# A change to a kernel

A Trainium2 kernel in raw Bass. Each change is traced through the code before it is run; then its result is given, and at the end why.

## The inputs

From the reference program:

~~~python
kernel_name = 'mk_adj_preln_d2_adj_512_ac8174'
_drawn_inputs = setup_inputs
def setup_inputs(seed: int = 0):
    np.random.seed(seed)
    _w = jnp.asarray
    def _rec_inputs():
        import jax
        import jax.numpy as jnp
        _gk = jax.random.key(seed)
        x = -0.0002928 + 1 * jax.random.normal(jax.random.fold_in(_gk, 1), (3327, 512), jnp.float32)
        _a = jax.random.bernoulli(jax.random.fold_in(_gk, 2), 0.00961827, (3327, 3327))
        _a = jnp.logical_or(_a, jnp.eye(3327, dtype=bool))
        _af = _a.astype(jnp.float32)
        adj = _af
        return x, adj
    x, adj = _rec_inputs()
    def _L0_gnn_setup():
        import jax, jax.numpy as jnp
        import numpy as np
        N = 8192
        F_IN = 512
        F_OUT = 512
        DENSITY = 0.01
        key = jax.random.key(seed)
        k_x, k_adj, k_w, k_b = jax.random.split(key, 4)
        input_features = jax.random.normal(k_x, (N, F_IN), dtype=jnp.float32)
        adj = (jax.random.uniform(k_adj, (N, N)) < DENSITY).astype(jnp.float32)
        idx = jnp.arange(N)
        adj = adj.at[idx, idx].set(1.0)
        W = jax.random.normal(k_w, (F_IN, F_OUT), dtype=jnp.float32) / np.sqrt(F_IN)
        b = jax.random.normal(k_b, (F_OUT,), dtype=jnp.float32) * 0.01
        return {'input_features': input_features, 'adj': adj, 'W': W, 'b': b}
    _L0_gnn_all = _L0_gnn_setup()
    _L0_gnn_in = {k: v for k, v in _L0_gnn_all.items() if k in ('W', 'b', )}
    del _L0_gnn_all
    def _L1_gnn_setup():
        import jax, jax.numpy as jnp
        import numpy as np
        N_HEADS = 4
        N_HIDDEN = 512
        SLOPE = 0.01
        NEG = -1000000000.0
        key = jax.random.key(seed)
        k1, k2, k3, k4 = jax.random.split(key, 4)
        N, F_IN = (8192, 512)
        h = jax.random.normal(k1, (N, F_IN), dtype=jnp.float32)
        W = jax.random.normal(k2, (F_IN, N_HIDDEN * N_HEADS), dtype=jnp.float32) * 0.05
        a = jax.random.normal(k3, (N_HEADS, 2 * N_HIDDEN, 1), dtype=jnp.float32) * 0.05
        adj_mat = jnp.where(jax.random.uniform(k4, (N, N)) < 0.01, 0.0, NEG).astype(jnp.float32)
        return {'h': h, 'adj_mat': adj_mat, 'W': W, 'a': a}
    _L1_gnn_all = _L1_gnn_setup()
    _L1_gnn_in = {k: v for k, v in _L1_gnn_all.items() if k in ('W', 'a', )}
    del _L1_gnn_all
    return {
        "x": x,
        "adj": adj,
        "L0_gnn_W": _L0_gnn_in["W"],
        "L0_gnn_b": _L0_gnn_in["b"],
        "L1_gnn_W": _L1_gnn_in["W"],
        "L1_gnn_a": _L1_gnn_in["a"],
    }
def setup_inputs(seed=0):
    import zlib
    import numpy as np
    out = dict(_drawn_inputs(seed))
    spreads = {}
    factors = {'L0_gnn_b': 6.089, 'L1_gnn_a': 5.031}
    for name, (base, spread) in spreads.items():
        noise = np.random.default_rng([zlib.crc32(name.encode()), seed]).standard_normal(out[name].shape)
        drawn = base * np.exp(spread * noise) if base else spread * noise
        out[name] = jnp.asarray(drawn.astype(out[name].dtype))
    for name, factor in factors.items():
        out[name] = (out[name] * factor).astype(out[name].dtype)
    return out
~~~

## The kernel

This version passes the check below. Parts that the changes do not touch are left out, as marked.

~~~python
import math
from contextlib import ExitStack
import concourse.bass as bass
from concourse import mybir
F32 = mybir.dt.float32
F16 = mybir.dt.float16
ALU = mybir.AluOpType
ACT = mybir.ActivationFunctionType
AX_X = mybir.AxisListType.X
RMAX = bass.bass_isa.ReduceOp.max
N = 3327
P = 128
NT = (N + P - 1) // P
NP = NT * P
# ... lines 15 to 17 left out
KT = D // P
H = 4
PAIRS = NT // 2
BW = 512
NB = (NP + BW - 1) // BW
FULL = NP // BW
LASTW = NP - FULL * BW
IT = BW // P
EPS = 1e-5
SLOPE = 0.01
HS = 2.0 ** 11
PS = 2.0 ** 15
ZS = 2.0 ** -27
WS = 2.0 ** 15
# ... lines 32 to 34 left out
COEF = RS / (ZS * HS * WS * H)
TINY = 1e-30
ADJ_RING = 4
# ... lines 38 to 42 left out
HL_RING = 3
def width(b):
    return BW if not isinstance(b, int) or b < FULL else LASTW
def gnn_kernel(nc, x, adjT, W0, b0, W1, a1, out):
    x1_dram = nc.dram_tensor("x1_dram", (NP, D), F32, kind="Internal").ap()
    max_dram = nc.dram_tensor("max_dram", (NP,), F32, kind="Internal").ap()
    c_dram = nc.dram_tensor("c_dram", (H, NP), F32, kind="Internal").ap()
    x_t = x.rearrange("(t p) d -> p t d", p=P)
    x1_t = x1_dram.rearrange("(t p) d -> p t d", p=P)
    adj_t = adjT.rearrange("(t p) i -> p t i", p=P)
    with ExitStack() as ctx:
        def sb(name, size, dt):
            return ctx.enter_context(nc.sbuf_tensor(name, [P, size], dt))
        def sem(name):
            return ctx.enter_context(nc.semaphore(name))
# ... lines 58 to 63 left out
        hl_reg = sb("hl_reg", HL_RING * 4 * BW, F16)
        ao_reg = sb("ao_reg", 8 * BW, F32)
        row_reg = sb("row_reg", BW, F32)
        h16 = h_reg[:].rearrange("p (t s d) -> p t s d", t=NT, s=2)
        xs = h_reg[:].bitcast(F32).rearrange("p (t d) -> p t d", t=NT)
# ... lines 69 to 72 left out
        w16 = w_reg[:].rearrange("p (k h s n) -> p k h s n", k=KT, h=H, s=2)
# ... lines 74 to 76 left out
        w_again = z32.rearrange("p (h n) -> p h n", h=H)
# ... lines 78 to 85 left out
        x_ring = adj_ring
        t16 = t_reg[:].bitcast(F16).rearrange("p (r u i) -> p r u i", r=6, u=2)
        l16 = hl_reg[:].rearrange("p (r u i) -> p r u i", r=6, u=2)
        row16 = row_reg[:].bitcast(F16).rearrange("p (u i) -> p u i", u=2)
        late16 = h_reg[:, 2 * 20 * D:2 * 24 * D].rearrange("p (r u i) -> p r u i", r=A_MORE, u=2)
        a_ring = ([t16[:, r] for r in range(6)] + [l16[:, r] for r in range(4)] + [row16]
                  + [late16[:, r] for r in range(A_MORE)])
# ... lines 93 to 98 stand in the diff
        c_bc = ring_reg[:, 0:H * BW].rearrange("p (h i) -> p h i", h=H)
        z16 = z_reg[:].rearrange("p (s k i) -> p s k i", s=2, k=KT)
        t_ring = t_reg[:].rearrange("p (s u d) -> p s u d", s=3, u=2)
        hl_ring = hl_reg[:].rearrange("p (r s u i) -> p r s u i", r=HL_RING, s=2, u=2)
        p_acc = ao_reg[:, 0:4 * BW].rearrange("p (a u i) -> p a u i", a=2, u=2)
# ... lines 104 to 106 left out
        ident = sb("ident", P, F32)
# ... lines 108 to 110 left out
        invalid = sb("invalid", 1, F32)
# ... lines 112 to 119 left out
        rs = sb("rs", NT, F32)
        nb = sb("nb", NT, F32)
# ... lines 122 to 130 stand in the diff
        w0sc = sb("w0sc", 1, F32)
        w0coef = sb("w0coef", 1, F32)
        degp = sb("degp", NT * NB, F32)
        deg = sb("deg", NT, F32)
        rdeg = sb("rdeg", NT, F32)
# ... lines 136 to 140 left out
        qq = ao_reg[:, NP + NT * 3 * H:NP + NT * 4 * H]
        lk = ao_reg[:, NP + NT * 4 * H:NP + NT * 5 * H]
        rows_mx = sb("rows_mx", NT, F32)
# ... lines 144 to 149 stand in the diff
        bst3 = bst[:].rearrange("p (t c) -> p t c", c=6)
        wa3 = wa[:].rearrange("p (k r) -> p k r", k=KT)
        degp3 = degp[:].rearrange("p (t b) -> p t b", b=NB)
        dn3 = dn.rearrange("p (h t) -> p h t", h=H)
        qq3 = qq.rearrange("p (h t) -> p h t", h=H)
        lk3 = lk.rearrange("p (h t) -> p h t", h=H)
        ev4 = ev.rearrange("p (q h t) -> p q h t", q=2, h=H)
        vv4 = vv[:].rearrange("p (q h t) -> p q h t", q=3, h=H)
        cc3 = rows_c[:].rearrange("p (h t) -> p h t", h=H)
# ... lines 159 to 166 stand in the diff
        dve_step = sem("dve_step")
        steps = [0]
        def link(dve, ins):
            steps[0] += 1
            ins.then_inc(dve_step, 1)
            dve.wait_ge(dve_step, steps[0])
        def ln_variances(dve, t0, t1, written, n_written, count, n_count):
            dve.wait_ge(written, n_written)
            for t in range(t0, t1):
                nc.vector.bn_aggr(mv3[:, t], bst3[:, t]).then_inc(count, 1)
            dve.wait_ge(count, n_count)
            nc.vector.tensor_scalar(ve[:, t0:t1], mv3[:, t0:t1, 1], EPS, None, ALU.add).then_inc(s_var, 1)
        def ln_scalars(dve, t0, t1, group):
            c = slice(t0, t1)
            dve.wait_ge(s_sqrt, group + 1)
            link(dve, nc.vector.reciprocal(y0[:, c], sd[:, c]))
            link(dve, nc.vector.tensor_tensor(y1[:, c], y0[:, c], y0[:, c], ALU.mult))
            link(dve, nc.vector.tensor_tensor(y1[:, c], y1[:, c], ve[:, c], ALU.mult))
            link(dve, nc.vector.tensor_scalar(y1[:, c], y1[:, c], -0.5, 1.5, ALU.mult, ALU.add))
            link(dve, nc.vector.scalar_tensor_tensor(out=rs[:, c], in0=y1[:, c], scalar=HS, in1=y0[:, c],
                                                     op0=ALU.mult, op1=ALU.mult))
            nc.vector.scalar_tensor_tensor(out=nb[:, c], in0=mv3[:, c, 0], scalar=-1.0, in1=rs[:, c],
                                           op0=ALU.mult, op1=ALU.mult).then_inc(s_ln, 1)
        def ln_sqrt(act, t0, t1, group):
            act.wait_ge(s_var, group + 1)
            nc.scalar.activation(sd[:, t0:t1], ve[:, t0:t1], ACT.Sqrt).then_inc(s_sqrt, 1)
        order = [FULL] + list(range(FULL))
        NA = NB * PAIRS
        LAST0 = NA - PAIRS
        groups0 = [(0, 2), (2, 4), (4, 8), (8, 14), (14, 20), (20, NT)]
        BIAS_PE = 12
        L0 = order[-1] * IT
        groups1 = [(t, t + IT) for t in range(0, L0, IT)] + [(FULL * IT, NT), (L0, L0 + 2),
                                                             (L0 + 2, L0 + 3), (L0 + 3, L0 + 4)]
        groups_mx = [(t, min(t + IT, NT)) for t in range(0, NT, IT)]
# ... lines 202 to 207 stand in the diff
            return stats_at(groups0[c][1] - 1)
        def tiles_of(c):
            return sum(t1 - t0 for t0, t1 in groups1[:c])
        def o_count(n):
            return sum(width(b) // P for b in order[:n])
# ... lines 213 to 222 left out
        def acc0(n, it):
            if n % 2 == 0:
                return z_ps[:, it]
            return o_ps[:, it] if it < 3 else c_ps[:]
# ... lines 227 to 252 left out
        mx_fold = sem("mx_fold")
        a_ready = sem("a_ready")
        a_pe = sem("a_pe")
        a_act = sem("a_act")
        o_ready = sem("o_ready")
        o_sb = sem("o_sb")
# ... lines 259 to 262 left out
        s_wmx = sem("s_wmx")
        s_wmax = sem("s_wmax")
        s_wsc = sem("s_wsc")
# ... lines 266 to 271 stand in the diff
        x1_out = [sem(f"x1_out{s}") for s in range(ADJ_RING)]
        mt_ps = sem("mt_ps")
        mt_red = sem("mt_red")
        st1_ready = sem("st1_ready")
        st1_split = sem("st1_split")
        hi1_done = sem("hi1_done")
        tr_ps = sem("tr_ps")
        tr_sb = sem("tr_sb")
        sd_ps = sem("sd_ps")
# ... lines 281 to 286 left out
        s_vv = sem("s_vv")
# ... lines 288 to 294 left out
        s_cexp = sem("s_cexp")
# ... lines 296 to 302 left out
        def load_c(sp, b, h):
            W = width(b)
            sp.dma_start(c_bc[:, h, 0:W], c_dram[h, bass.ds(b * BW, W)].partition_broadcast(P)
                         ).then_inc(c_in[h], 16)
        def load_max(sp, b):
            W = width(b)
            sp.dma_start(max_bc[:, 0:W], max_dram[bass.ds(b * BW, W)].partition_broadcast(P)).then_inc(mb_in, 16)
        def load_e(sp, b, p):
            W = width(b)
            sp.dma_start(e_blk[:, bass.ds(p * 2, 2), 0:W],
                         adj_t[:, bass.ds(p * 2, 2), bass.ds(b * BW, W)]).then_inc(e_in[p], 16)
        def load_x1(sp, b):
            n = width(b) // P
            sp.dma_start(out_acc[:, 0:n], x1_t[:, bass.ds(b * IT, n), :]).then_inc(x1_in, 16)
        LOAD0 = PAIRS + 3
# ... lines 318 to 333 stand in the diff
        e_ready = sem("e_ready")
# ... lines 335 to 378 left out
        def exp_e(act, b, p):
            W = width(b)
# ... lines 381 to 383 left out
        def subtract_max(dve, b, p):
            W = width(b)
# ... lines 386 to 644 left out
        def layer2_tensor(pe):
# ... lines 646 to 673 left out
            def project(b, h):
                W = width(b)
# ... lines 676 to 700 left out
            for u in range(2):
# ... lines 702 to 705 left out
                for k in range(KT):
                    for n, (hs, ps) in enumerate(((0, 0), (0, 1), (1, 0))):
# ... lines 708 to 713 stand in the diff
            blocks(pe, body)
        with nc.Block() as block:
            @block.sync
            def _(sp):
                def load_x(c):
                    t0, t1 = groups0[c]
                    sp.dma_start(xs[:, t0:t1], x_t[:, t0:t1, :]).then_inc(x_in[c], 16)
                def load_adj(g):
                    n, p = divmod(g, PAIRS)
                    W = width(order[n])
# ... lines 724 to 738 left out
                load_w0(3)
# ... lines 740 to 746 stand in the diff
                            if k == 0:
# ... lines 748 to 752 left out
                    for k in range(KT):
                        if g == RELOAD0 + SPLIT_STEP * k:
                            if k == 0:
                                sp.wait_ge(s_wsc, 1)
# ... lines 757 to 782 stand in the diff
                load_max(sp, 0)
# ... lines 784 to 795 stand in the diff
                load_x1(sp, 0)
                layer2_sync(sp)
            @block.gpsimd
            def _(pool):
                nc.gpsimd.memset(ident[:], 0.0).then_inc(s_ident0, 1)
# ... lines 801 to 809 left out
                nc.gpsimd.memset(ones_m, 1.0).then_inc(s_const, 1)
# ... lines 811 to 817 stand in the diff
                pool.wait_ge(s_lib, 1)
                nc.gpsimd.tensor_tensor(warm[:], ones32[:], ones32[:], ALU.add)
                layer2_gpsimd(pool)
            @block.vector
            def _(dve):
                def awork(g):
                    n, p = divmod(g, PAIRS)
                    b, s = order[n], g % ADJ_RING
                    W = width(b)
# ... lines 827 to 844 left out
                def w1_chunk(n):
# ... lines 846 to 850 left out
                    nc.vector.tensor_reduce(wmx[:, n:n + 1], w_raw[:, k, h], AX_X, ALU.max,
                                            apply_absolute_value=True).then_inc(s_wred, 1)
                    for r in (2 * h, 2 * h + 1):
                        link(dve, nc.vector.tensor_tensor_reduce(
                            out=wa_junk, in0=w_raw[:, k, h], in1=a_bc[:, r], scale=1.0, scalar=0.0,
# ... lines 856 to 873 stand in the diff
                    dve.wait_ge(w0_in[k], 16)
                    nc.vector.tensor_reduce(w0m[:, k:k + 1], w0_raw[:, k * D:(k + 1) * D], AX_X, ALU.max,
                                            apply_absolute_value=True).then_inc(s_w0red, 1)
                def b0_maximum():
                    dve.wait_ge(b0_in, 16)
                    nc.vector.tensor_reduce(w0m[:, KT:KT + 1], b0_bc, AX_X, ALU.max,
                                            apply_absolute_value=True).then_inc(s_w0red, 1)
# ... lines 881 to 916 left out
                def hidden_sum(t):
# ... lines 918 to 921 left out
                    ins = nc.vector.scalar_tensor_tensor(out=h, in0=o_ps[:, 2] if t % 2 == 0 else c_ps[:], scalar=SH,
# ... lines 923 to 936 left out
                def reduce_max(c, i, bank):
                    t0, t1 = groups_mx[c]
                    dve.wait_ge(mt_ps, i + 1)
                    nc.vector.tensor_reduce(rows_mx[:, t0:t1],
                                            bank[:, 0:(t1 - t0) * P].rearrange("p (t i) -> p t i", i=P),
                                            AX_X, ALU.max).then_inc(mt_red, 1)
# ... lines 943 to 968 left out
                for i in range(2, NT + 6):
# ... lines 970 to 983 left out
                    for c in range(2, NG0):
                        if i == group_at(c):
                            variances0(c)
                    if i == 6:
# ... lines 988 to 993 stand in the diff
                    c, odd = divmod(g - CHUNK0, 2)
# ... lines 995 to 1000 left out
                    for k in range(KT):
                        if g == RELOAD0 + SPLIT_STEP * k + 3:
# ... lines 1003 to 1065 stand in the diff
                nc.vector.tensor_tensor(dn3, sd4[:, :, 1], dh, ALU.subtract).then_inc(s_dn, 1)
                link(dve, nc.vector.tensor_tensor(qq3, sd4[:, :, 0], dh, ALU.add))
                link(dve, nc.vector.scalar_tensor_tensor(out=lk3, in0=qq3, scalar=SLOPE, in1=qq3,
                                                         op0=ALU.mult, op1=ALU.max))
                nc.vector.scalar_tensor_tensor(out=cc3, in0=qq3, scalar=SLOPE, in1=lk3,
                                               op0=ALU.mult, op1=ALU.subtract).then_inc(s_carg, 1)
                dve.wait_ge(s_vv, 2)
                nc.vector.tensor_scalar(vv4[:, 2], ev4[:, 0], -PS, None, ALU.mult).then_inc(s_vvp, 1)
# ... lines 1074 to 1078 left out
            def _(act):
# ... lines 1080 to 1101 left out
                def degrees(g):
                    n, p = divmod(g, PAIRS)
                    W = width(order[n])
# ... lines 1105 to 1111 left out
                def evacuate(n):
# ... lines 1113 to 1115 left out
                    for it in range(last + 1):
                        if it < last:
                            act.wait_ge(o_ready, before + it + 1)
                        else:
                            act.wait_ge(a_pe, (n + 1) * PAIRS)
# ... lines 1121 to 1127 stand in the diff
                                         scale=w0sc[:]).then_inc(s_w0hi, 1)
# ... lines 1129 to 1138 left out
                nc.scalar.activation(b0_16, b0_bc, ACT.Copy, scale=w0sc[:]).then_inc(s_b0hi, 1)
                for i in range(3, NT + 5):
# ... lines 1141 to 1145 left out
                        relu0(i)
# ... lines 1147 to 1154 stand in the diff
                    n, p = divmod(g, PAIRS)
                    if p == PAIRS - 1 and n >= 1:
# ... lines 1157 to 1220 stand in the diff
                    act.wait_ge(cr_ps, 1)
                    nc.scalar.activation(c_st[0:H * NT], o_ps[0:H * NT, 0, 0:P], ACT.Copy).then_inc(cr_sb, 1)
                layer2_scalar(act, c_first, c_rows, high1_one)
            @block.tensor
            def _(pe):
# ... lines 1226 to 1265 left out
                def pair(g):
# ... lines 1267 to 1274 left out
                    for it in range(its):
# ... lines 1276 to 1282 left out
                        elif p == PAIRS - 1:
                            mm.then_inc(o_ready, 1)
                def transpose_max(c, bank):
                    t0, t1 = groups_mx[c]
                    for t in range(t0, t1):
                        mm = nc.tensor.transpose(bank[:, (t - t0) * P:(t - t0 + 1) * P],
                                                 adj_max[:, t * P:(t + 1) * P], ident[:])
                    mm.then_inc(mt_ps, 1)
                def max_rows():
# ... lines 1292 to 1310 stand in the diff
                        pe.wait_ge(mt_red, len(early_max))
                    pair(g)
                    if g == MAX_PE:
                        pe.wait_ge(mx_fold, EARLY_N)
                        pe.wait_ge(o_sb, o_count(EARLY_N))
# ... lines 1316 to 1390 left out
~~~

## The check

Each version is built for the chip and then run in the instruction-level simulator with its race detector on. The run must end, and the outputs must be finite and agree with the reference within bounds. A version can fail by a data race, a semaphore race, a deadlock, NaN or inf, wrong values, a read of memory that it has not written, or a refusal by the build. The simulator fills memory that was never written with NaN and refuses most reads of bytes that still belong to an earlier tile.

## Change 1, to the kernel above

~~~diff
--- before.py
+++ after.py
@@ -93,6 +93,7 @@
         blk_max = hl32[:, 4 * BW:6 * BW].rearrange("p (u i) -> p u i", u=2)
         ones_m = hl32[:, 4 * BW:4 * BW + P]
         ht1 = hl32[:, 4 * BW:6 * BW].rearrange("p (r k i) -> p r k i", r=2, k=KT)
+        ht1_16 = hl_reg[:, 8 * BW:12 * BW].rearrange("p (r s k i) -> p r s k i", r=2, s=2, k=KT)
         ln1_stage = z32.rearrange("p (s u d) -> p s u d", s=2, u=2)
         adj_max = ao_reg[:, 0:NP]
         junk = ao_reg[:, NP:NP + BW].bitcast(F16).rearrange("p (u i) -> p u i", u=2)
@@ -122,9 +123,10 @@
         wa = sb("wa", KT * 2 * H, F32)
         wmx = ao_reg[:, 4 * BW * 2 - KT * H:]
         w0m = sb("w0m", KT + 1, F32)
-        wmx1 = sb("wmx1", 1, F32)
-        wmax = sb("wmax", 1, F32)
-        wsc = sb("wsc", 1, F32)
+        wmx1 = sb("wmx1", 2, F32)
+        wmax = sb("wmax", 2, F32)
+        wsc = sb("wsc", 2, F32)
+        wacoef = sb("wacoef", 2, F32)
         coef0 = sb("coef0", 1, F32)
         w0mx = sb("w0mx", 1, F32)
         w0max = sb("w0max", 1, F32)
@@ -144,6 +146,13 @@
         rows_c = sb("rows_c", H * NT, F32)
         max_st = ao_reg[:, NP + NT * 5 * H:NP + NT * 5 * H + P]
         c_st = max_st
+        ident16 = ao_reg[:, NP + 648:NP + 712].bitcast(F16)
+        wa16 = ao_reg[:, NP + 712:NP + 744].bitcast(F16).rearrange("p (k s r) -> p k s r", k=KT, s=2)
+        late_h = ao_reg[:, 2 * BW:5 * BW].bitcast(F16).rearrange("p (t s d) -> p t s d", t=3, s=2)
+        sdc = ao_reg[:, 0:NT * 2 * H]
+        sdc3 = sdc.rearrange("p (t r) -> p t r", r=2 * H)
+        sd_rt = sdc.rearrange("p (t r) -> p r t", r=2 * H)
+        sd4 = sdc.rearrange("p (t h r) -> p h r t", h=H, r=2)
         rinv = sb("rinv", 2 * IT, F32)
         rcoef = sb("rcoef", IT, F32)
         mv3 = mv[:].rearrange("p (t c) -> p t c", c=2)
@@ -159,8 +168,8 @@
         z_ps = ctx.enter_context(nc.psum_tensor("z_ps", [P, KT, 512], F32))
         o_ps = ctx.enter_context(nc.psum_tensor("o_ps", [P, 3, 512], F32))
         c_ps = ctx.enter_context(nc.psum_tensor("c_ps", [P, 512], F32))
-        sd_rt = c_ps[:, 0:NT * 2 * H].rearrange("p (t r) -> p r t", r=2 * H)
-        sd4 = c_ps[:, 0:NT * 2 * H].rearrange("p (t h r) -> p h r t", h=H, r=2)
+        sc_ps = c_ps[:, 0:NT * 4 * H].rearrange("p (t s r) -> p t s r", t=NT, s=2)
+        o16 = o_ps[:].bitcast(F16)
         s_var = sem("s_var")
         s_sqrt = sem("s_sqrt")
         s_ln = sem("s_ln")
@@ -202,6 +211,7 @@
         tiles1 = [t for t0, t1 in groups1 for t in range(t0, t1)]
         pairs1 = [t // 2 for t in tiles1[::2]]
         NG0, NG1 = len(groups0), len(groups1)
+        EARLY = 4
         def stats_at(t):
             return 2 + (t - 4) // 2 if t < 20 else t - 10
         def group_at(c):
@@ -266,6 +276,12 @@
         w_hi = sem("w_hi")
         w_lo = sem("w_lo")
         xr_in = [sem(f"xr_in{s}") for s in range(ADJ_RING)]
+        xe_in = [sem(f"xe_in{j}") for j in range(EARLY)]
+        xe_out = [sem(f"xe_out{j}") for j in range(EARLY)]
+        late_in = sem("late_in")
+        s_i16 = sem("s_i16")
+        s_wa16 = sem("s_wa16")
+        s_sdc = sem("s_sdc")
         x1_ready = sem("x1_ready")
         x1_bst = sem("x1_bst")
         s_mv1 = sem("s_mv1")
@@ -318,16 +334,19 @@
         CHUNK0 = PAIRS + 6
         RELOAD0 = CHUNK0 + 2 * KT * H + 4
         SPLIT_STEP = 4
-        LN1_AT = [math.ceil(6 + 5 * m / 3) for m in range(NT - 1)]
+        LN1_AT = [math.ceil(5 + 1.9 * m) for m in range(NT - 1)]
         LATE_SPLIT = PAIRS - IT // 2
         EARLY_N = 4
         early_max = [FULL, 0, 1, 2]
         late_max = [3, 4, 5]
         LATE_MAX_AT = [4, 10, 16]
-        MR_AT = 24
+        MR_AT = 28
         MAX_PE = EARLY_N * PAIRS + 5
         MAX_DVE = MAX_PE + A_RING + A_MORE + 2
-        MR_TILE = 1 + sum(a <= MR_AT for a in LN1_AT)
+        SUM_G = LAST0 + 2
+        BACK_G = SUM_G + 8
+        def unit(i):
+            return i // 2 if i < NT - 2 else PAIRS - 1 + i - (NT - 2)
         out_st = sem("out_st")
         e_here = sem("e_here")
         e_sub = sem("e_sub")
@@ -708,6 +727,7 @@
                         mm = nc.tensor.matmul(z_ps[:, k], h16[:, u, hs, k * P:(k + 1) * P], hl_ring[:, 0, ps, u],
                                               start=u == 0 and n == 0, stop=False)
             mm.then_inc(hl_free, 1)
+            pe.wait_ge(late_in, 16)
             def body(b):
                 for h in range(H):
                     segment(b, h)
@@ -740,7 +760,25 @@
                 sp.dma_start(b0_bc, b0.partition_broadcast(P)).then_inc(b0_in, 16)
                 for c in range(2, NG0):
                     load_x(c)
+                def load_early(j):
+                    p = pairs1[j]
+                    if j >= 2:
+                        sp.wait_ge(st1_split, j - 1)
+                    sp.dma_start(ln1_stage[:, j % 2], x_t[:, 2 * p:2 * p + 2, :]).then_inc(xe_in[j], 16)
+                def store_early(j):
+                    p = pairs1[j]
+                    sp.wait_ge(x1_ready, 2 * (j + 1))
+                    sp.dma_start(x1_t[:, 2 * p:2 * p + 2, :], ln1_stage[:, j % 2]).then_inc(xe_out[j], 16)
                 for g in range(NA):
+                    if g == SUM_G - 4:
+                        sp.wait_ge(w_lo, KT)
+                        load_early(0)
+                        load_early(1)
+                    for j in range(2):
+                        if g == SUM_G + 5 + j:
+                            store_early(j)
+                        if g == SUM_G + 9 + j:
+                            load_early(2 + j)
                     load_adj(g)
                     for k in range(KT):
                         if g == LOAD0 + SPLIT_STEP * k:
@@ -757,26 +795,30 @@
                             else:
                                 sp.wait_ge(w_lo, k)
                             load_w1(k, w_again, wr_in[k])
-                def load_x1_pair(i):
+                def load_x1_pair(j):
+                    i = j - EARLY
                     s = (NA + i) % ADJ_RING
                     if i < ADJ_RING:
                         sp.wait_ge(adj_done, NA + i - ADJ_RING + 1)
                     else:
                         sp.wait_ge(x1_out[s], 16 * (i // ADJ_RING))
-                        sp.wait_ge(st1_ready, 2 * (i - ADJ_RING + 1))
-                    p = pairs1[i]
+                        sp.wait_ge(st1_ready, 2 * (j - ADJ_RING + 1))
+                    p = pairs1[j]
                     sp.dma_start(x_ring[:, s], x_t[:, 2 * p:2 * p + 2, :]).then_inc(xr_in[s], 16)
-                def store_x1(i):
-                    p = pairs1[i]
-                    sp.wait_ge(x1_ready, 2 * (i + 1))
-                    sp.dma_start(x1_t[:, 2 * p:2 * p + 2, :], x_ring[:, (NA + i) % ADJ_RING]
-                                 ).then_inc(x1_out[(NA + i) % ADJ_RING], 16)
-                for i in range(ADJ_RING):
-                    load_x1_pair(i)
-                for i in range(LATE_SPLIT):
-                    store_x1(i)
-                    if i >= 1 and i + ADJ_RING - 1 < PAIRS:
-                        load_x1_pair(i + ADJ_RING - 1)
+                def store_x1(j):
+                    p, s = pairs1[j], (NA + j - EARLY) % ADJ_RING
+                    sp.wait_ge(x1_ready, 2 * (j + 1))
+                    sp.dma_start(x1_t[:, 2 * p:2 * p + 2, :], x_ring[:, s]).then_inc(x1_out[s], 16)
+                load_x1_pair(EARLY)
+                store_early(2)
+                load_x1_pair(EARLY + 1)
+                store_early(3)
+                load_x1_pair(EARLY + 2)
+                load_x1_pair(EARLY + 3)
+                for j in range(EARLY, LATE_SPLIT):
+                    store_x1(j)
+                    if j > EARLY and j + ADJ_RING - 1 < PAIRS:
+                        load_x1_pair(j + ADJ_RING - 1)
                 sp.wait_ge(mr_sb, 1)
                 sp.dma_start(max_dram.rearrange("(t i) -> t i", i=P), max_st[0:NT]).then_inc(mr_out, 16)
                 sp.wait_ge(mr_out, 16)
@@ -784,12 +826,18 @@
                 for p in range(PAIRS):
                     sp.wait_ge(a_pe, LAST0 + p + 1)
                     load_e(sp, 0, p)
-                for i in range(LATE_SPLIT, PAIRS):
-                    store_x1(i)
+                for j in range(LATE_SPLIT, PAIRS):
+                    store_x1(j)
+                sp.wait_ge(a_pe, NA)
+                sp.wait_ge(st1_split, PAIRS)
+                sp.dma_start(h16[:, L0:L0 + 3], late_h).then_inc(late_in, 16)
                 sp.wait_ge(cr_sb, 1)
                 sp.dma_start(c_dram.rearrange("h (t i) -> (h t) i", i=P), c_st[0:H * NT]).then_inc(cr_out, 16)
-                for i in range(PAIRS - ADJ_RING, PAIRS):
+                for j in range(EARLY):
+                    sp.wait_ge(xe_out[j], 16)
+                for i in range(PAIRS - EARLY - ADJ_RING, PAIRS - EARLY):
                     sp.wait_ge(x1_out[(NA + i) % ADJ_RING], 16 * (i // ADJ_RING + 1))
+                sp.wait_ge(late_in, 16)
                 sp.wait_ge(cr_out, 16)
                 for h in range(1, H):
                     load_c(sp, 0, h)
@@ -811,7 +859,7 @@
                 nc.gpsimd.memset(b0_one, HS / (P // 2)).then_inc(s_const, 1)
                 pool.wait_ge(s_const, 6)
                 nc.gpsimd.partition_all_reduce(warm[:], ones32[:], P, RMAX).then_inc(s_lib, 1)
-                pool.wait_ge(s_wmx, 1)
+                pool.wait_ge(s_wmx, 2)
                 nc.gpsimd.partition_all_reduce(wmax[:], wmx1[:], P, RMAX).then_inc(s_wmax, 1)
                 pool.wait_ge(s_dmx, 1)
                 nc.gpsimd.partition_all_reduce(dall[:], dmx[:], P, RMAX).then_inc(s_dall, 1)
@@ -856,18 +904,27 @@
                             op0=ALU.mult, op1=ALU.add, accum_out=wa3[:, k, r:r + 1]))
                 def w1_maximum():
                     dve.wait_ge(s_wred, KT * H)
-                    nc.vector.tensor_reduce(wmx1[:], wmx, AX_X, ALU.max).then_inc(s_wmx, 1)
+                    nc.vector.tensor_reduce(wmx1[:, 0:1], wmx, AX_X, ALU.max).then_inc(s_wmx, 1)
+                    nc.vector.tensor_reduce(wmx1[:, 1:2], wa[:], AX_X, ALU.max,
+                                            apply_absolute_value=True).then_inc(s_wmx, 1)
+                    nc.vector.tensor_scalar(ident16, ident[:], 1.0, None, ALU.mult).then_inc(s_i16, 1)
                 def w1_scale():
                     dve.wait_ge(s_wmax, 1)
                     link(dve, nc.vector.tensor_scalar(wmax[:], wmax[:], TINY, None, ALU.max))
                     link(dve, nc.vector.reciprocal(wsc[:], wmax[:]))
-                    nc.vector.tensor_scalar(coef0[:], wmax[:], COEF, None, ALU.mult)
+                    nc.vector.tensor_scalar(coef0[:], wmax[:, 0:1], COEF, None, ALU.mult)
+                    link(dve, nc.vector.tensor_scalar(wacoef[:, 0:1], wmax[:, 1:2], 1.0 / (HS * WS), None, ALU.mult))
+                    nc.vector.tensor_scalar(wacoef[:, 1:2], wacoef[:, 0:1], SLOPE, None, ALU.mult)
                     link(dve, nc.vector.tensor_scalar(invalid[:], valid[:, NT - 1:NT], -1.0, 1.0, ALU.mult,
                                                       ALU.add))
                     nc.vector.tensor_scalar(wsc[:], wsc[:], WS, None, ALU.mult).then_inc(s_wsc, 1)
+                    dve.wait_ge(s_wsc, 1)
+                    link(dve, nc.vector.tensor_scalar(wa[:], wa[:], wsc[:, 1:2], None, ALU.mult))
+                    link(dve, nc.vector.tensor_scalar(wa16[:, :, 0], wa3, 1.0, None, ALU.mult))
+                    nc.vector.tensor_tensor(wa16[:, :, 1], wa3, wa16[:, :, 0], ALU.subtract).then_inc(s_wa16, 1)
                 def w1_split(k):
                     dve.wait_ge(w_hi, k + 1)
-                    nc.vector.scalar_tensor_tensor(out=w16[:, k, :, 1], in0=w_again, scalar=wsc[:],
+                    nc.vector.scalar_tensor_tensor(out=w16[:, k, :, 1], in0=w_again, scalar=wsc[:, 0:1],
                                                    in1=w16[:, k, :, 0], op0=ALU.mult,
                                                    op1=ALU.subtract).then_inc(w_lo, 1)
                 def w0_maximum(k):
@@ -988,6 +1045,79 @@
                         b0_scale()
                     if i >= NT:
                         awork(i - NT)
+                def degrees1(t0, t1):
+                    c = slice(t0, t1)
+                    dve.wait_ge(a_act, 2 * (LAST0 + t1 // 2))
+                    link(dve, nc.vector.tensor_reduce(deg[:, c], degp3[:, c], AX_X, ALU.add))
+                    if t1 == NT:
+                        link(dve, nc.vector.tensor_tensor(deg[:, NT - 1:NT], deg[:, NT - 1:NT], invalid[:], ALU.add))
+                    link(dve, nc.vector.reciprocal(rdeg[:, c], deg[:, c]))
+                    link(dve, nc.vector.tensor_scalar(rdeg[:, c], rdeg[:, c], w0coef[:], None, ALU.mult))
+                def x1_place(i):
+                    j = i // 2
+                    return ln1_stage[:, j % 2, i % 2] if j < EARLY else x_ring[:, (NA + j - EARLY) % ADJ_RING, i % 2]
+                def x1_tile(i):
+                    t, j = tiles1[i], i // 2
+                    if i % 2 == 0:
+                        if j < EARLY:
+                            dve.wait_ge(xe_in[j], 16)
+                        else:
+                            dve.wait_ge(xr_in[(NA + j - EARLY) % ADJ_RING], ((j - EARLY) // ADJ_RING + 1) * 16)
+                    it = t - L0
+                    if 0 <= it < IT:
+                        if it < IT - 1:
+                            dve.wait_ge(o_ready, (IT - 1) * (NB - 2) + 1 + it + 1)
+                        else:
+                            dve.wait_ge(a_pe, NA)
+                        o = acc0(NB - 1, it)
+                    else:
+                        dve.wait_ge(o_sb, o_count(order.index(t // IT)) + t % IT + 1)
+                        o = xs[:, t]
+                    nc.vector.scalar_tensor_tensor(out=x1_place(i), in0=o, scalar=rdeg[:, t:t + 1],
+                                                   in1=x1_place(i), op0=ALU.mult, op1=ALU.add).then_inc(x1_ready, 1)
+                def x1_stats(i):
+                    dve.wait_ge(x1_ready, i + 1)
+                    nc.vector.bn_stats(bst3[:, tiles1[i]], x1_place(i)).then_inc(x1_bst, 1)
+                def x1_sums(i0, i1):
+                    for i in range(i0, i1):
+                        x1_tile(i)
+                    for i in range(i0, i1):
+                        x1_stats(i)
+                def split1(j):
+                    t, n = tiles1[2 * j], 2
+                    dve.wait_ge(hi1_done, j + 1)
+                    h = late_h[:, 0:2] if t == L0 else h16[:, t:t + 2]
+                    nc.vector.tensor_tensor(h[:, :, 1], ln1_stage[:, j % 2], h[:, :, 0],
+                                            ALU.subtract).then_inc(st1_split, 1)
+                def split1_one(u):
+                    dve.wait_ge(hi1_done, PAIRS + u)
+                    h = late_h[:, 2] if u == 0 else h16[:, tiles1[NT - 1]]
+                    nc.vector.tensor_tensor(h[:, 1], ln1_stage[:, (PAIRS - 1) % 2, u], h[:, 0],
+                                            ALU.subtract).then_inc(st1_split, 1)
+                def variances1(c):
+                    t0, t1 = groups1[c]
+                    ln_variances(dve, t0, t1, x1_bst, tiles_of(c + 1), s_mv1, tiles_of(c + 1))
+                def early1(n):
+                    if n == 0:
+                        degrees1(0, EARLY)
+                        x1_sums(0, 2)
+                    if n == 1:
+                        x1_sums(2, 4)
+                    if n == 2:
+                        variances1(0)
+                        ln_scalars(dve, *groups1[0], NG0)
+                    if n == 4:
+                        split1(0)
+                        degrees1(EARLY, 2 * EARLY)
+                    if n == 5:
+                        split1(1)
+                    if n == 8:
+                        x1_sums(4, 6)
+                    if n == 9:
+                        x1_sums(6, 8)
+                    if n == 10:
+                        variances1(1)
+                        ln_scalars(dve, *groups1[1], NG0 + 1)
                 done = 6
                 for g in range(done, NA):
                     awork(g)
@@ -1003,63 +1133,39 @@
                             w1_split(k)
                     if 0 <= g - MAX_DVE < len(early_max):
                         reduce_max(early_max[g - MAX_DVE], g - MAX_DVE, acc0(1, g - MAX_DVE))
-                dve.wait_ge(a_act, 2 * NA)
-                link(dve, nc.vector.tensor_reduce(deg[:], degp3, AX_X, ALU.add))
-                link(dve, nc.vector.tensor_tensor(deg[:, NT - 1:NT], deg[:, NT - 1:NT], invalid[:], ALU.add))
-                link(dve, nc.vector.reciprocal(rdeg[:], deg[:]))
-                link(dve, nc.vector.tensor_scalar(rdeg[:], rdeg[:], w0coef[:], None, ALU.mult))
-                def x1_tile(i):
-                    t, s, u = tiles1[i], (NA + i // 2) % ADJ_RING, i % 2
-                    if u == 0:
-                        dve.wait_ge(xr_in[s], (i // 2 // ADJ_RING + 1) * 16)
-                    it = t - L0
-                    if 0 <= it < IT:
-                        if it < IT - 1:
-                            dve.wait_ge(o_ready, (IT - 1) * (NB - 2) + 1 + it + 1)
-                        else:
-                            dve.wait_ge(a_pe, NA)
-                        o = acc0(NB - 1, it)
-                    else:
-                        dve.wait_ge(o_sb, o_count(order.index(t // IT)) + t % IT + 1)
-                        o = xs[:, t]
-                    nc.vector.scalar_tensor_tensor(out=x_ring[:, s, u], in0=o, scalar=rdeg[:, t:t + 1],
-                                                   in1=x_ring[:, s, u], op0=ALU.mult,
-                                                   op1=ALU.add).then_inc(x1_ready, 1)
-                def x1_stats(i):
-                    dve.wait_ge(x1_ready, i + 1)
-                    nc.vector.bn_stats(bst3[:, tiles1[i]], x_ring[:, (NA + i // 2) % ADJ_RING, i % 2]).then_inc(x1_bst, 1)
-                def split1(j):
-                    p = pairs1[j]
-                    dve.wait_ge(hi1_done, j + 1)
-                    nc.vector.tensor_tensor(h16[:, 2 * p:2 * p + 2, 1], ln1_stage[:, j % 2],
-                                            h16[:, 2 * p:2 * p + 2, 0], ALU.subtract).then_inc(st1_split, 1)
-                def split1_one(u):
-                    t = tiles1[NT - 2 + u]
-                    dve.wait_ge(hi1_done, PAIRS + u)
-                    nc.vector.tensor_tensor(h16[:, t, 1], ln1_stage[:, (PAIRS - 1) % 2, u], h16[:, t, 0],
-                                            ALU.subtract).then_inc(st1_split, 1)
-                split = 0
+                    early1(g - SUM_G)
+                degrees1(2 * EARLY, NT)
+                split = 2
                 for c, (t0, t1) in enumerate(groups1):
                     i0, i1 = tiles_of(c), tiles_of(c + 1)
+                    if c < 2:
+                        continue
                     if c == NG1 - 1:
+                        split1_one(0)
                         for p in range(E_PRE0):
                             subtract_max(dve, 0, p)
                     for i in range(i0, i1, 2):
-                        for k in range(i, min(i + 2, i1)):
-                            x1_tile(k)
-                        for k in range(i, min(i + 2, i1)):
-                            x1_stats(k)
-                    ln_variances(dve, t0, t1, x1_bst, i1, s_mv1, i1)
-                    while split < min(i0 // 2, LATE_SPLIT):
+                        x1_sums(i, min(i + 2, i1))
+                        if split < min(i0 // 2, PAIRS - 1):
+                            split1(split)
+                            split += 1
+                    variances1(c)
+                    while split < min(i0 // 2, PAIRS - 1):
                         split1(split)
                         split += 1
                     ln_scalars(dve, t0, t1, NG0 + c)
-                    if c < len(late_max):
-                        reduce_max(late_max[c], len(early_max) + c, o_ps[:, 2])
-                split1(LATE_SPLIT)
-                split1_one(0)
+                    if 0 <= c - 2 < len(late_max):
+                        reduce_max(late_max[c - 2], len(early_max) + c - 2, o_ps[:, 2])
+                dve.wait_ge(sd_ps, NT - 1)
+                for t0, t1 in ((0, L0 + 3), (L0 + 4, NT)):
+                    nc.vector.tensor_scalar(sdc3[:, t0:t1], sc_ps[:, t0:t1, 0], 1.0, None, ALU.mult).then_inc(s_sdc, 1)
+                dve.wait_ge(s_sdc, 2)
+                for t0, t1 in ((0, L0 + 3), (L0 + 4, NT)):
+                    nc.vector.tensor_tensor(sdc3[:, t0:t1], sdc3[:, t0:t1], sc_ps[:, t0:t1, 1], ALU.add).then_inc(s_sdc, 1)
                 subtract_max(dve, 0, E_PRE0)
                 dve.wait_ge(sd_ps, NT)
+                nc.vector.tensor_scalar(sdc3[:, L0 + 3], sc_ps[:, L0 + 3, 0], 1.0, None, ALU.mult).then_inc(s_sdc, 1)
+                dve.wait_ge(s_sdc, 5)
                 nc.vector.tensor_reduce(dmx[:], sd_rt, AX_X, ALU.max).then_inc(s_dmx, 1)
                 dve.wait_ge(s_dall, 1)
                 dh = dall[:].rearrange("p (h r) -> p h r", r=2)[:, :, 1:2].broadcast_to((P, H, NT))
@@ -1121,7 +1227,7 @@
                         nc.scalar.activation(xs[:, b * IT + it], acc0(n, it), ACT.Copy).then_inc(o_sb, 1)
                 def w1_high(k):
                     act.wait_ge(wr_in[k], 16)
-                    nc.scalar.activation(w16[:, k, :, 0], w_again, ACT.Copy, scale=wsc[:]).then_inc(w_hi, 1)
+                    nc.scalar.activation(w16[:, k, :, 0], w_again, ACT.Copy, scale=wsc[:, 0:1]).then_inc(w_hi, 1)
                 def w0_high(k):
                     act.wait_ge(s_w0sc, 1)
                     nc.scalar.activation(w0_16[:, 0, k], w0_raw[:, k * D:(k + 1) * D], ACT.Copy,
@@ -1147,8 +1253,36 @@
                     for c in range(2, NG0):
                         if i == group_at(c):
                             group0(c)
+                def relu1(i):
+                    t, j = tiles1[i], i // 2
+                    if i % 2 == 0 and j >= EARLY:
+                        act.wait_ge(st1_split, j - 1)
+                    if j < EARLY:
+                        act.wait_ge(xe_out[j], 16)
+                        x1 = ln1_stage[:, j % 2, i % 2]
+                    else:
+                        x1 = x_ring[:, (NA + j - EARLY) % ADJ_RING, i % 2]
+                    nc.scalar.activation(ln1_stage[:, j % 2, i % 2], x1, ACT.Relu, bias=nb[:, t:t + 1],
+                                         scale=rs[:, t:t + 1]).then_inc(st1_ready, 1)
+                def high1(j):
+                    t = tiles1[2 * j]
+                    act.wait_ge(st1_ready, 2 * j + 2)
+                    if t == L0:
+                        act.wait_ge(mt_ps, NB)
+                    h = late_h[:, 0:2] if t == L0 else h16[:, t:t + 2]
+                    nc.scalar.activation(h[:, :, 0], ln1_stage[:, j % 2], ACT.Copy).then_inc(hi1_done, 1)
                 for g in range(NA):
+                    if g == SUM_G + 2:
+                        ln_sqrt(act, *groups1[0], NG0)
+                    if g == NA - 1:
+                        ln_sqrt(act, *groups1[1], NG0 + 1)
                     degrees(g)
+                    for j in range(2):
+                        if g == SUM_G + 3 + j:
+                            act.wait_ge(s_ln, NG0 + 1)
+                            relu1(2 * j)
+                            relu1(2 * j + 1)
+                            high1(j)
                     for k in range(KT):
                         if g == RELOAD0 + SPLIT_STEP * k + 1:
                             w1_high(k)
@@ -1157,64 +1291,83 @@
                         evacuate(n - 1)
                 def transposed1(i):
                     act.wait_ge(tr_ps, i + 1)
+                    if i == 0:
+                        act.wait_ge(mx_fold, NB)
                     if i >= 2:
                         act.wait_ge(sd_ps, i - 1)
-                    nc.scalar.activation(ht1[:, i % 2], o_ps[:, i % 2].rearrange("p (k i) -> p k i", k=KT),
-                                         ACT.Copy).then_inc(tr_sb, 1)
+                    if i < NT - 1:
+                        nc.scalar.activation(ht1_16[:, i % 2], o16[:, i % 2].rearrange("p (s k i) -> p s k i", s=2, k=KT),
+                                             ACT.Copy).then_inc(tr_sb, 1)
+                    else:
+                        nc.scalar.activation(ht1[:, i % 2], o_ps[:, i % 2].rearrange("p (k i) -> p k i", k=KT),
+                                             ACT.Copy).then_inc(tr_sb, 1)
                 def max_rows():
                     act.wait_ge(mr_ps, 1)
                     nc.scalar.activation(max_st[0:NT], o_ps[0:NT, 2, 0:P], ACT.Copy).then_inc(mr_sb, 1)
-                def high1(j):
-                    p = pairs1[j]
-                    if j >= LATE_SPLIT:
+                def high1_one(u):
+                    act.wait_ge(st1_ready, NT - 1 + u)
+                    if u == 1:
                         act.wait_ge(a_pe, NA)
-                    act.wait_ge(st1_ready, 2 * j + 2)
-                    nc.scalar.activation(h16[:, 2 * p:2 * p + 2, 0], ln1_stage[:, j % 2],
-                                         ACT.Copy).then_inc(hi1_done, 1)
-                def high1_one(u):
-                    t = tiles1[NT - 2 + u]
-                    act.wait_ge(a_pe, NA)
-                    act.wait_ge(st1_ready, NT - 1 + u)
-                    nc.scalar.activation(h16[:, t, 0], ln1_stage[:, (PAIRS - 1) % 2, u],
-                                         ACT.Copy).then_inc(hi1_done, 1)
-                act.wait_ge(w_lo, KT)
-                ln_sqrt(act, *groups1[0], NG0)
-                for c, (t0, t1) in enumerate(groups1):
+                    h = late_h[:, 2] if u == 0 else h16[:, tiles1[NT - 1]]
+                    nc.scalar.activation(h[:, 0], ln1_stage[:, (PAIRS - 1) % 2, u], ACT.Copy).then_inc(hi1_done, 1)
+                def relus1(c):
                     act.wait_ge(s_ln, NG0 + c + 1)
-                    for t in range(t0, t1):
-                        i = tiles_of(c) + t - t0
-                        j = i // 2
-                        s = (NA + j) % ADJ_RING
-                        if t == t1 - 1 and t1 - t0 == IT:
-                            ln_sqrt(act, *groups1[c + 1], NG0 + c + 1)
-                        if i % 2 == 0 and j >= 2:
-                            act.wait_ge(st1_split, j - 1)
-                            act.wait_ge(tr_ps, 2 * (j - 1))
-                        nc.scalar.activation(ln1_stage[:, j % 2, i % 2], x_ring[:, s, i % 2], ACT.Relu,
-                                             bias=nb[:, t:t + 1], scale=rs[:, t:t + 1]).then_inc(st1_ready, 1)
-                        if i % 2 and j < LATE_SPLIT:
-                            high1(j)
-                        if 0 < i < NT - 1:
-                            transposed1(i - 1)
-                        if i == NT - 2:
-                            transposed1(i)
-                        if i == MR_TILE:
-                            max_rows()
-                        if c == NG1 - 2:
-                            high1(LATE_SPLIT)
-                            high1_one(0)
-                        if t == t1 - 1 and t1 - t0 < IT and c + 1 < NG1:
-                            ln_sqrt(act, *groups1[c + 1], NG0 + c + 1)
+                def next_sqrt(c):
+                    ln_sqrt(act, *groups1[c + 1], NG0 + c + 1)
+                relus1(1)
+                relu1(4)
+                relu1(5)
+                high1(2)
+                transposed1(0)
+                relu1(6)
+                relu1(7)
+                transposed1(1)
+                high1(3)
+                next_sqrt(1)
+                transposed1(2)
+                back = 3
+                for c in range(2, 5):
+                    relus1(c)
+                    for j in (2 * c, 2 * c + 1):
+                        relu1(2 * j)
+                        transposed1(back)
+                        relu1(2 * j + 1)
+                        high1(j)
+                        if j == 2 * c + 1:
+                            next_sqrt(c)
+                        transposed1(back + 1)
+                        back += 2
+                for c in (5, 6):
+                    i0 = tiles_of(c)
+                    relus1(c)
+                    relu1(i0)
+                    transposed1(back)
+                    relu1(i0 + 1)
+                    high1(i0 // 2)
+                    next_sqrt(c)
+                    transposed1(back + 1)
+                    back += 2
+                    if c == 5:
+                        max_rows()
+                transposed1(back)
+                relus1(7)
+                relu1(NT - 2)
+                high1_one(0)
+                for i in range(back + 1, NT - 1):
+                    transposed1(i)
+                next_sqrt(7)
+                relus1(8)
+                relu1(NT - 1)
                 transposed1(NT - 1)
                 exp_e(act, 0, 0)
                 act.wait_ge(s_dn, 1)
-                for q, f in ((0, 1.0), (1, SLOPE)):
-                    nc.scalar.activation(ev4[:, q], dn3, ACT.Exp, scale=f / HS).then_inc(s_vv, 1)
+                for q in range(2):
+                    nc.scalar.activation(ev4[:, q], dn3, ACT.Exp, scale=wacoef[:, q:q + 1]).then_inc(s_vv, 1)
                 act.wait_ge(s_carg, 1)
-                nc.scalar.activation(cc3, cc3, ACT.Exp, scale=1.0 / HS).then_inc(s_cexp, 1)
+                nc.scalar.activation(cc3, cc3, ACT.Exp, scale=wacoef[:, 0:1]).then_inc(s_cexp, 1)
                 exp_e(act, 0, 1)
                 def c_first():
-                    act.wait_ge(x1_out[0], 16 * sum((NA + i) % ADJ_RING == 0 for i in range(PAIRS)))
+                    act.wait_ge(x1_out[0], 16 * sum((NA + i) % ADJ_RING == 0 for i in range(PAIRS - EARLY)))
                     nc.scalar.activation(c_bc[:, 0], o_ps[:, 1], ACT.Copy).then_inc(c0_sb, 1)
                 def c_rows():
                     act.wait_ge(mr_out, 16)
@@ -1292,19 +1445,38 @@
                     pe.wait_ge(mt_red, NB)
                     nc.tensor.transpose(o_ps[0:NT, 2, 0:P], rows_mx[:], ident[:]).then_inc(mr_ps, 1)
                 def transpose1(i):
-                    pe.wait_ge(st1_ready, i + 1)
+                    t = tiles1[i]
+                    if i == 0:
+                        pe.wait_ge(o_sb, o_count(NB - 1))
                     if i >= 2:
                         pe.wait_ge(tr_sb, i - 1)
-                    for k in range(KT):
-                        mm = nc.tensor.transpose(o_ps[:, i % 2, k * P:(k + 1) * P],
-                                                 ln1_stage[:, (i // 2) % 2, i % 2, k * P:(k + 1) * P], ident[:])
+                    if i < NT - 1:
+                        pe.wait_ge(st1_split, unit(i) + 1)
+                        pe.wait_ge(s_i16, 1)
+                        h = late_h[:, t - L0] if L0 <= t < L0 + 3 else h16[:, t]
+                        for s in range(2):
+                            for k in range(KT):
+                                mm = nc.tensor.transpose(o16[:, i % 2, (s * KT + k) * P:(s * KT + k + 1) * P],
+                                                         h[:, s, k * P:(k + 1) * P], ident16)
+                    else:
+                        pe.wait_ge(st1_ready, i + 1)
+                        for k in range(KT):
+                            mm = nc.tensor.transpose(o_ps[:, i % 2, k * P:(k + 1) * P],
+                                                     ln1_stage[:, (i // 2) % 2, i % 2, k * P:(k + 1) * P], ident[:])
                     mm.then_inc(tr_ps, 1)
                 def scores(i):
                     t = tiles1[i]
                     pe.wait_ge(tr_sb, i + 1)
+                    pe.wait_ge(s_wa16, 1)
                     for k in range(KT):
-                        mm = nc.tensor.matmul(c_ps[:, t * 2 * H:(t + 1) * 2 * H], ht1[:, i % 2, k], wa3[:, k],
-                                              start=k == 0, stop=k == KT - 1)
+                        if i < NT - 1:
+                            for s in range(2):
+                                mm = nc.tensor.matmul(c_ps[:, t * 4 * H:(t + 1) * 4 * H], ht1_16[:, i % 2, s, k],
+                                                      wa16[:, k].rearrange("p s r -> p (s r)"),
+                                                      start=k == 0 and s == 0, stop=k == KT - 1 and s == 1)
+                        else:
+                            mm = nc.tensor.matmul(c_ps[:, t * 4 * H:t * 4 * H + 2 * H], ht1[:, i % 2, k], wa3[:, k],
+                                                  start=k == 0, stop=k == KT - 1)
                     mm.then_inc(sd_ps, 1)
                 for g in range(LAST0):
                     if g == (EARLY_N + 1) * PAIRS:
~~~

### Trace

1. Hunks in order.
- Views: `ht1_16` lies over `ht1`. `ident16`, `wa16`, `late_h` and `sdc` go into `ao_reg`.
- `wmx1`, `wmax` and `wsc` widen to 2; `wacoef` is new.
- `sd_rt`/`sd4` move from `c_ps` to SBUF `sdc`; `sc_ps` and `o16` view PSUM.
- New semaphores are `xe_in`, `xe_out`, `late_in`, `s_i16`, `s_wa16`, `s_sdc`. The schedule constants change.
- Tensor waits on `late_in` in layer 2.
- Sync gets early loads/stores through `ln1_stage`, a `late_h` DMA and new final waits.
- Pool waits `s_wmx` 2. Vector gets wa scaling and splitting, early sums and the `sdc` copies.
- Scalar gets reordered relu/high/transposed work. Tensor gets fp16 transposes and 16-column scores.

2. Constants. NT=26, NB=7, PAIRS=13, NA=91, LAST0=78, L0=20, SUM_G=80. `tiles1` is 0..19, 24, 25, 20, 21, 22, 23, so i=25 is tile 23. `groups1` has 9 groups with starts 0, 4, 8, 12, 16, 20, 22, 24, 25 in i.

3. Do the `ao_reg` views collide? `max_st` ends at NP+648. `ident16` takes 64 words to NP+712, holding 128 halves. `wa16` takes 32 words to NP+744 = 4072, holding 64 halves = 4·2·8. `wmx` starts at 4080. `late_h` is words 1024 to 2560, inside `adj_max`; `act.wait_ge(mt_ps, NB)` precedes its first write, and seven max transposes give 7. `sdc` (0:208) is written after `sd_ps` 25, which the later Tensor queue work signals. These are closed. `p_acc` covers words 0 to 2048 and meets `late_h`; its layer-2 writers are left out, so nothing is concluded there.

4. Scaling. Pool waits for both maxima, then reduces two columns. `wsc[:, 1:2]` becomes WS/max|wa|, `wa` is scaled in place, and `wa16` holds high and low parts, each step linked. The peak is 32768, inside fp16. Score = HS·WS/max times the true value, and `wacoef` is max/(HS·WS), with SLOPE in column 1. Both exponentials and `cc3` use it. The leaky form is homogeneous, so the values agree.

5. Early pipeline, first trip. At g=76 Sync waits `w_lo` 4, which Vector reaches at g=70, then fills both halves of `ln1_stage`, formerly `w_again`. At g=80 Vector waits `a_act` ≥ 160, met by 80 degree steps, and sums tiles 0 and 1. At g=81 it sums 2 and 3. Scalar at g=82 takes the sqrt, and at g=83 waits `s_ln` 7 and `xe_out[0]`. Sync stores at g=85, after loading g=84, which depends on slots already past. Vector at g=84 waits `hi1_done` 1, which Scalar gives in that chain. No cycle appears.

6. Is reuse of half 0 safe? `load_early(2)` at g=89 waits `st1_split` 1, which follows `hi1_done`, which follows the in-place relu, which follows `xe_out[0]` 16. So both the DMA read and the engine reads are finished. Vector at g=88 waits `xe_in[2]`; Sync reaches g=89 after loading g=88, which needs only older `adj_done`. Closed by the `st1_split` wait.

7. Middle trip. Pair 8 is x-ring i=4: it waits `x1_out` 16 of pair 4 and `st1_ready` 10. The loop j=5 calls `load_x1_pair(8)` after `store_x1(5)`. The final waits use i=5..8 of nine ring pairs, and the four early pairs have `xe_out` waits. `c_first` counts nine pairs as well.

8. Split counts. Two splits are early, then splits reach 4, 6, 8, 10, 11, 12 after groups 2 to 7, and `split1_one(0)` gives 13. `transpose1(24)` asks for unit 12 plus 1 = 13. Scalar's `high1_one(0)` comes before `transposed1(20..24)` and after `s_ln` of group 7, so Vector can reach that split. `late_in` waits `st1_split` 13 and `a_pe` 91, covering all three late tiles and the late a-ring bytes. The Tensor tail that places these calls is left out; with increasing `LN1_AT` positions no printed wait closes a cycle.

9. fp16 transposes. `o16[:, r]` holds 1024 halves, exactly one bank, in unit steps of 128. The Trainium skill's PSUM page says transposes write the input dtype and that aligned pairs land correctly. `ident16` has the same dtype and `s_i16` guards it. `ht1_16` slot r is 2048 bytes, equal to the fp32 slot. Scalar waits `mx_fold` 7 before overwriting `blk_max`, and `o_sb` 22 frees `o_ps` and `c_ps` for Tensor.

10. Score layout. Tile t has 16 columns and the last tile uses only its first 8. 26·16 = 416 columns fit bank `c_ps`. Each group finishes before the next `start`, so clearing bits loses nothing. The `sdc` copies skip tile 23's absent low half, and `s_sdc` waits of 2 and 5 match 2+2+1 increments.

11. What may Tensor be doing during the first `sdc` copies? Vector says `dve.wait_ge(sd_ps, NT - 1)`, so scores 0 to 24 are complete. It then reads `sc_ps[:, 0:23]` and `sc_ps[:, 24:26]`, twice each. Tensor's `scores(25)` writes `c_ps` columns 368 to 375, in the same 2 KiB bank and all four quadrants. It waits only `tr_sb` 26 and `s_wa16`. `tr_sb` 26 comes from `transposed1(25)`, after `relu1(25)`, which waits `s_ln` of group 8. Vector raised that before these copies.

12. Is there an edge back from the copies to `scores(25)`? No printed instruction on Tensor or Scalar waits `s_sdc`; it is waited only by Vector. The removed arrangement read `c_ps` only after `sd_ps` 26. So four Vector reads and the last four matmuls share a bank without order. The columns are disjoint, so no byte is wrong by itself. The skill's PSUM page warns that disjoint columns of one bank and quadrant still collide. Scalar's relu, the transposes and a copy stand before the matmul, which probably separates them in time, but no semaphore does.

13. Weighing. Values, space, slot reuse and wait counts hold on the printed lines. The one open fault is the unordered `c_ps` bank access between Vector's early copy and Tensor's `scores(25)`. It is certain as missing order and only possible as an overlap in time; a detector that compares bytes or actual overlap would let it through. The forecast is a bank conflict reported as a data race, held with limited confidence.

Verdict before the run: it fails with a data race (chance of passing: 48 in 100).

### Result

The version failed with a data race.

~~~text
PsumBankConflict: PSUM bank conflict (core 0): PE WRITE(c_ps) and the earlier DVE READ(c_ps) both use PSUM bank 7, partitions 0-31, and nothing orders them: the earlier instruction is DVE instruction #650 and engine PE is only synchronized with DVE instructions through #646.
Prior Instruction I-2117 : DVE TensorTensor out=[dt.float32@ao_reg_set+192:[[4096, 128], [1, 16]]] in=[dt.float32@ao_reg_set+192:[[4096, 128], [1, 16]], dt.float32@c_ps_set+392:[[512, 128], [16, 2], [1, 8]]] op=AluOpType.add  update:S[s_sdc]++1
Current Instruction I-12871 :  PE Matmult wait:S[s_wa16]>=1 out=[dt.float32@c_ps_set+368:[[512, 128], [1, 8]]] in=[dt.float32@wa_set:[[32, 128], [1, 8]], dt.float32@hl_reg_set+2560:[[3072, 128], [1, 128]]] start_tensor_calc=True stop_tensor_calc=False tile_size=(128, 128) tile_position=(0, 0) 
~~~

## Trying a fix

Steps 11 and 12 found it. DVE #650 is the second add, reading `c_ps` from 392; the PE Matmult at 368 is `scores(25)`, and PE knows DVE only through #646. A repair can make that matmul wait for `s_sdc` 4: two copies plus two adds.

~~~diff
--- before.py
+++ after.py
@@ -1469,4 +1469,6 @@
                     pe.wait_ge(tr_sb, i + 1)
                     pe.wait_ge(s_wa16, 1)
+                    if i == NT - 1:
+                        pe.wait_ge(s_sdc, 4)
                     for k in range(KT):
                         if i < NT - 1:
~~~

Counts 1 to 4 come from the four early Vector instructions, so all their bank reads end before the first matmul of tile 23. They need only `sd_ps` 25, which precedes `scores(25)` provided the left-out Tensor tail keeps increasing order, so no cycle is expected. The fifth increment follows `sd_ps` 26 and thus the new wait. The main risk is a fault in layer 2 over `ao_reg` that this one hid. Chance of passing: 80 in 100.

The patched version passed the check.

The pass confirms that the missing order was the bank fault; the patched version was not run on a chip. The patch cures it, holding tile 23's scores behind the four early reads. It gives up the overlap between those reads and the last scores, and keeps the rest of the change. The forecast that no cycle arises rested on the left-out order of the Tensor tail. The four early instructions do not need `sd_ps` 25 alone: the two adds also wait for `s_sdc` 2, which the two copies raise, and that adds no wait on Tensor. The printed code shows no second place to mend.

## Why change 1 failed

The deciding rule is in the Trainium skill's PSUM page: two engines on one bank and quadrant need an order, even at disjoint columns. The kernel before the change read `c_ps` for these scores only after `sd_ps` 26, which protected it.

By that page, a real overlap on a chip raises `PSUM_COLLISION` and can corrupt the read. Whether the two would overlap in time is not known.

The trace in hindsight. Steps 11 and 12 decided it, with the right bank, columns and missing edge. Step 4 is false in "each step linked": the WS product into `wsc` and the low-half subtraction into `wa16[:, :, 1]` are not linked. The first raises `s_wsc`, which Vector itself waits for before it reads `wsc`; the second raises `s_wa16`, and its inputs are linked. The open doubt of step 13, whether a detector would need an actual overlap, is settled: this one reports missing order. Steps 3 and 8 rested partly on left-out lines, the `p_acc` writers and the placement of the Tensor tail. The pass of the patched version shows that neither makes the simulator check fail.

To carry over. Any two engines' accesses to the same PSUM bank and quadrant need an order, even if the columns are disjoint. When an evacuation is moved ahead of the last matmul there, check that something orders the matmul after the reads.
